# A change to a kernel

A Trainium2 kernel in raw Bass for eight cores. Each change is traced through the code before it is run; then its result is given, and at the end why.

## The inputs

From the reference program:

~~~python
kernel_name = 'mk_seq_postln_d1_jaxref_r4_e8eba2'
~~~

The reference program's inputs, by name, type and shape, before any split over the cores:

~~~text
L0_attn_x: float32 [1, 4096, 512]
L0_attn_Wq: float32 [512, 512]
L0_attn_Wk: float32 [512, 512]
L0_attn_Wv: float32 [512, 512]
L0_attn_Wg: float32 [512, 512]
L0_attn_Wp: float32 [512, 512]
L0_ffn_W_up: float32 [2048, 512]
L0_ffn_W_gate: float32 [2048, 512]
L0_ffn_W_down: float32 [512, 2048]
~~~

## The kernel

This version passes the check below. Parts that the changes do not touch are left out, as marked.

~~~python
from contextlib import ExitStack
import numpy as np
import concourse.bass as bass
import concourse.mybir as mybir
from concourse.alu_op_type import AluOpType as ALU
ACT = mybir.ActivationFunctionType
AX = mybir.AxisListType
F32 = mybir.dt.float32
F32R = mybir.dt.float32r
F16 = mybir.dt.float16
F8 = mybir.dt.float8e4
P = 128
CORES = 8
TOKENS, D, E = 4096, 512, 2048
KT = D // P
ET = E // P
OWN = TOKENS // CORES
TT = OWN // P
PREFIX = (TOKENS - OWN) // P
BLOCK_OF_CORE = (7, 5, 2, 0, 6, 4, 3, 1)
FIRST = 4
PAIRS = (PREFIX - FIRST) // 2
HALF = D // 2
X_SLOTS = 2
KV_SLOTS = 4
T_SLOTS = 4
PIECE = 1024
MATS = 3
PER_MAT = D * E // (P * PIECE)
PIECES = MATS * PER_MAT
# ... lines 31 to 37 stand in the diff
LAST_PARTS = [slice(0, D - P), slice(D - P, D)]
ROW_SCALE = 64.0
H_SCALE = 8.0
RMS_EPS = float(np.finfo(np.float32).eps)
LN_EPS = 1e-5
NORM_FLOOR = 1e-30
QUANT_EPS = 1e-8
V_, K_ = range(2)
UP, GATE = range(2)
PARTS = ((0, 0), (0, 1), (1, 0))
EARLY = [("fv", t) for t in range(FIRST)] + [("fk", t) for t in range(FIRST)]
PLAIN = [(kind, c) for c in range(FIRST, FIRST + 2) for kind in ("pk", "pv")]
OWNED = [(kind, m) for kind in ("k", "v", "q", "g", "s") for m in range(4)]
FULL = EARLY + PLAIN + OWNED
# ... lines 52 to 59 left out
ORDER_FULL = {use: n + 1 for n, use in enumerate(FULL)}
# ... lines 61 to 67 left out
PRODUCTS = ("P1", "P2", "P6", "P7", "P5", "P3", "P4")
A11, A12, A22, S1, S2, S3, S4 = range(7)
T1, T2, T3, T4 = range(4)
# ... lines 71 to 102 left out
def coded(t):
    return CODE_ORDER.index(t) + 1
# ... lines 105 to 116 left out
def build(nc, x_first, x_rows, x_pairs, x_own_t, x_own_rows, w_vk, w_late, w_ffn, out):
    ctx = ExitStack()
    def sem(name):
        return ctx.enter_context(nc.semaphore(name))
    def sb(name, shape, dt, where=ctx):
        return where.enter_context(nc.sbuf_tensor(name, shape, dt))
    def overlay(*lives):
        made = []
        for n, life in enumerate(lives):
            stack = ctx if n == len(lives) - 1 else ExitStack()
            made.append([sb(*buffer, stack) for buffer in life])
            if stack is not ctx:
                stack.close()
        return made
    causal = sb("causal", [P, P], F32)
    ident = sb("ident", [P, P], F32)
    ones = sb("ones", [P, P], F32)
    warm = sb("warm", [P, 1], F32)
    minus_half = sb("minus_half", [P, FIRST], F32)
    minus_one = sb("minus_one", [P, 2], F32)
    norm = sb("norm", [P, PREFIX], F32R)
    rest = sb("rest", [P, PREFIX], F32)
    ident_r = sb("ident_r", [P, P], F32R)
    ssq = sb("ssq", [P, PREFIX], F32)
    rms = sb("rms", [P, PREFIX], F32)
    ssq_own = sb("ssq_own", [P, TT], F32)
    rms_own = sb("rms_own", [P, TT], F32)
    asum = sb("asum", [P, PIECES], F32)
    msum = sb("msum", [P, MATS], F32)
    msum_all = sb("msum_all", [P, MATS], F32)
    scale = sb("scale", [P, MATS], F32)
    thr = sb("thr", [P, MATS], F32)
    nthr = sb("nthr", [P, MATS], F32)
    ffn_scale = sb("ffn_scale", [P, 6], F32)
    stats = sb("stats", [P, TT, 6], F32)
    ln = sb("ln", [P, TT, 2], F32)
    rstd = sb("rstd", [P, TT], F32)
    shift = sb("shift", [P, TT], F32)
    stats2 = sb("stats2", [P, TT + 1, 6], F32)
    ln2 = sb("ln2", [P, TT, 2], F32)
    rstd2 = sb("rstd2", [P, TT], F32)
    (raw_vk, raw_first), (_, stage_e), (codes,) = overlay(
# ... lines 159 to 165 stand in the diff
        [("w_t_high", [P, 4, 2, D], F32), ("t_raw", [P, 4, 2, D], F32)],
        [("w_t", [P, 2, 4, 2, D], F32R)],
        [("w_q", [P, 2, KT, D], F32R), ("w_g", [P, 2, KT, D], F32R)],
        [("kv", [P, 2, KT, D], F32R)],
        [("hT", [P, 2, ET, OWN], F16)])
    (rows,), (late,) = overlay(
        [("rows", [P, X_SLOTS, 2, D], F32)],
        [("late", [P, LATE_SLOTS, 2, D], F32)])
# ... lines 174 to 184 stand in the diff
        [("x_early", [P, 2, KT, FIRST * P], F32R)],
        [("x_odd_rest", [P, 10, HALF], F32), ("odd_raw", [P, 4, HALF], F32)],
        [("x_odd", [P, 2, 7, HALF], F32R), ("stage_s", [P, PIECE], F32)],
        [("gate_place", [P, KT, OWN], F32), ("stage_c", [P, 2, PIECE], F32)],
        [("gateT", [P, KT, OWN], F32), ("sT", [P, 2, (4 + 3 + 2 + 1) * P], F32R)])
    (u32, y32, yT, silu_u, h32), (kT, v_own), (kv_parts,) = overlay(
        [("u32", [P, TT, D], F32), ("y32", [P, TT, D], F32), ("yT", [P, 2, KT, OWN], F16), ("silu_u", [P, 2, OWN], F32),
# ... lines 192 to 198 stand in the diff
    below = sb("below", [P, PIECE], F16)
# ... lines 200 to 205 stand in the diff
        return x_odd if q % 2 else x_even
    def combined_raw(q):
        return odd_raw if q % 2 else even_raw
    def slot_of_piece(s):
        if s < RESIDENT:
            return stage_r[:, s, :]
        if s < STREAM:
            return stage_e[:, (s - RESIDENT + 2) % SPARE, :]
        if s == STREAM:
            return stage_s[:]
        return stage_d[:] if s == STREAM + 3 else stage_c[:, s - STREAM - 1, :]
    def bank(use):
        kind, n = use
        if kind == "fk":
            return state[n]
        if kind == "fv":
            return work[n]
        if use in PLAIN:
            return work[PLAIN.index(use)]
        return work[(ORDER_OWN[use] + 3) % 4]
    bank_x, bank_z = work[0], work[2]
    def bank_y(q):
        return work[1] if q % 2 else work[3]
    def norm_bank(q):
        return bank_y(q)
    def slot32(use):
        return t32[:, (ORDER_SPLIT[use] - 1) % T_SLOTS, :]
    def columns(use):
        return OWN - P * use[1] if use[0] == "s" else D
    def parts_of(use, part):
# ... lines 236 to 242 left out
        if kind == "s":
            return score_parts(n, part)
        return kv_parts[:, n % KV_SLOTS, kind in ("fv", "pv"), part, :]
    def score_parts(j, part):
        first = sum(OWN - P * i for i in range(j))
        return sT[:, part, first:first + OWN - P * j]
    warm_ready, ones_ready, consts_ready, fill_done = (sem(n) for n in ("warm_ready", "ones_ready", "consts_ready", "fill_done"))
    first_loaded = [sem(f"first_loaded{k}") for k in range(KT)]
    vk_loaded = [[sem(f"vk_loaded{k}_{n}") for n in range(2)] for k in range(KT)]
    x_loaded = [sem(f"x_loaded{s}") for s in range(X_SLOTS)]
    rows_loaded = [sem(f"rows_loaded{s}") for s in range(X_SLOTS)]
    piece_loaded = [sem(f"piece_loaded{s}") for s in range(STREAM + 4)]
    traw_ready, thi_ready, tlo_ready = sem("traw_ready"), sem("thi_ready"), sem("tlo_ready")
    norm_ready, rest_ready, norms_spread, inverse_ready, ident_ready = (sem(n) for n in ("norm_ready", "rest_ready", "norms_spread", "inverse_ready", "ident_ready"))
    x_scaled, combined = sem("x_scaled"), sem("combined")
    product_done, snapshot_taken, quarter_added, quarter_silu = (
        sem(n) for n in ("product_done", "snapshot_taken", "quarter_added", "quarter_silu"))
    late_loaded = [sem(f"late_loaded{s}") for s in range(LATE_SLOTS)]
    rows_own_loaded = sem("rows_own_loaded")
    firsthi_ready, firstlo_ready = sem("firsthi_ready"), sem("firstlo_ready")
    whi_ready, wlo_ready, latehi_ready, latelo_ready = (sem(n) for n in ("whi_ready", "wlo_ready", "latehi_ready", "latelo_ready"))
    ssq_own_ready, ms_own_ready, rms_own_ready, row_spread, rms_row_ready = (
        sem(n) for n in ("ssq_own_ready", "ms_own_ready", "rms_own_ready", "row_spread", "rms_row_ready"))
    bank_full, bank_read, bank_scaled, function_done = (sem(n) for n in ("bank_full", "bank_read", "bank_scaled", "function_done"))
    masked, hi_ready, lo_ready = sem("masked"), sem("hi_ready"), sem("lo_ready")
    ssq_ready, rms_eps_ready, rms_ready = sem("ssq_ready"), sem("rms_eps_ready"), sem("rms_ready")
    xhi_ready, xlo_ready = sem("xhi_ready"), sem("xlo_ready")
    chunk_done, state_done = sem("chunk_done"), sem("state_done")
    abs_done, msum_ready, msum_all_ready, thr_ready = (sem(n) for n in ("abs_done", "msum_ready", "msum_all_ready", "thr_ready"))
    small, scales_ready = sem("small"), sem("scales_ready")
    below_ready, piece_coded = sem("below_ready"), sem("piece_coded")
    kvhi_ready, kvlo_ready = sem("kvhi_ready"), sem("kvlo_ready")
    o_done, gated, oghi_ready, oglo_ready = (sem(n) for n in ("o_done", "gated", "oghi_ready", "oglo_ready"))
# ... lines 276 to 281 stand in the diff
        sem(n) for n in ("z_ready", "stats2_ready", "mean2_ready", "centred", "var2_ready", "rstd2_ready"))
    out_ready, last_half_ready, out_stored = sem("out_ready"), sem("last_half_ready"), sem("out_stored")
    def wait_bank_read(engine, use):
        if use[0] == "n":
            engine.wait_ge(rms_row_ready, 1)
        elif scaled(use):
            engine.wait_ge(bank_scaled, ORDER_COLUMNS[use])
        else:
            engine.wait_ge(bank_read, ORDER_ROWS[use])
    def wait_rows(engine, n):
        engine.wait_ge(rows_loaded[n % X_SLOTS], 16 * (n // X_SLOTS + 1))
# ... lines 293 to 298 left out
    block = ctx.enter_context(nc.Block())
    @block.sync
    def _(sp):
# ... lines 302 to 309 left out
        def load_piece(n):
            t, slot = LOADS[n]
            if earlier_in_slot(n):
                before = earlier_in_slot(n)[-1]
                old = LOADS[before][0]
                if last_load(old) == before:
                    sp.wait_ge(piece_coded, coded(old))
# ... lines 317 to 342 left out
        sp.wait_ge(bank_full, len(EARLY))
# ... lines 344 to 362 left out
        sp.wait_ge(product_done, product(PAIRS - 1, "P4"))
# ... lines 364 to 374 left out
        for tt in range(TT - 1):
            sp.wait_ge(out_ready, tt + 1)
            sp.dma_start(out[tt], y32[:, tt, :]).then_inc(out_stored, 16)
        for done, half in zip(((out_ready, TT), (last_half_ready, 1)), LAST_PARTS):
# ... lines 379 to 382 left out
    def _(pe):
        def passes(dst, lhs, rhs, start, stop):
            for n, (a, b) in enumerate(PARTS):
                mm = pe.matmul(dst, lhs(a), rhs(b), start=start and n == 0, stop=stop and n == 2, skip_group_check=True)
# ... lines 387 to 399 left out
        def early(kind, n, k, parts):
            for t in range(FIRST):
                for a, b in parts:
                    mm = pe.matmul(bank((kind, t))[:], x_early[:, a, k, t * P:(t + 1) * P], w_kv[:, n, b, k, :],
# ... lines 404 to 406 left out
        def project(kind, n, c):
            pe.wait_ge(bank_read, ORDER_ROWS["fv", PLAIN.index((kind, c))])
            for k in range(KT):
                tile = k if c == FIRST else KT + (k + 2) % KT
                block, first = tile // 2, tile % 2 * P
                mm = passes(bank((kind, c))[:], lambda a: x_even[:, a, block, first:first + P],
                            lambda b: w_kv[:, n, b, k, :], k == 0, k == KT - 1)
            mm.then_inc(bank_full, 1)
        def multiply(q, dst, block, other, start=True):
            for k in range(2):
                mm = passes(dst[:], lambda a: x_parts(q)[:, a, block, k * P:(k + 1) * P], lambda b: other(b, k), start and k == 0, k == 1)
# ... lines 418 to 424 left out
        def spread_norms(q):
# ... lines 426 to 433 left out
            for n, c in enumerate(chunks_of(q)):
                mm = pe.matmul(norm_bank(q)[:, n * P:(n + 1) * P], norm[:, c:c + 1].broadcast_to((P, P)), ident_r[:], start=n == 0,
                               stop=True, skip_group_check=True)
            mm.then_inc(norms_spread, 1)
        def add_to_state(c, tiles=range(KT)):
# ... lines 439 to 441 left out
            for t in tiles:
                mm = passes(state[t][:], lambda a: kv_parts[:, c % KV_SLOTS, 0, a, t * P:(t + 1) * P],
# ... lines 444 to 481 left out
        def own_transposed(kind, weight, m, needed=None):
            free_bank((kind, m))
            for k in range(KT):
                if needed is not None and m == 0:
                    pe.wait_ge(latelo_ready, needed + k // 2 + 1)
                mm = passes(bank((kind, m))[:], lambda a: weight[:, a, k, m * P:(m + 1) * P], lambda b: x_own[:, b, k, :],
                            k == 0, k == KT - 1)
            mm.then_inc(bank_full, 1)
        def own_v(t):
            free_bank(("v", t))
            for k in range(KT):
                mm = passes(bank(("v", t))[:], lambda a: x_own[:, a, k, t * P:(t + 1) * P], lambda b: w_kv[:, V_, b, k, :],
                            k == 0, k == KT - 1)
            mm.then_inc(bank_full, 1)
        def scores(j):
            free_bank(("s", j))
            for m in range(KT):
                if j == 0:
                    pe.wait_ge(lo_ready, ORDER_SPLIT["q", m])
                mm = passes(bank(("s", j))[:, 0:OWN - P * j], lambda a: kT[:, a, m, j * P:(j + 1) * P],
# ... lines 502 to 506 left out
        def own_values(m):
            for j in range(TT):
                if m == 0:
                    pe.wait_ge(lo_ready, ORDER_SPLIT["s", j])
                mm = passes(state[m][:, j * P:OWN], lambda a: v_own[:, j, a, m * P:(m + 1) * P],
# ... lines 512 to 514 left out
        for _ in range(WARM_UP):
# ... lines 516 to 542 left out
        for t in range(TT):
            mm = pe.matmul(bank(("n", 0))[:, t * P:(t + 1) * P], rms_own[:, t:t + 1].broadcast_to((P, P)), ident[:], start=t == 0,
                           stop=True, skip_group_check=True)
        mm.then_inc(row_spread, 1)
# ... lines 547 to 565 left out
        def project_out(tt, k):
            mm = passes(work[tt][:], lambda a: ogT[:, a, k, tt * P:(tt + 1) * P], lambda b: w_out[:, b, k, :],
                        k == 0, k == KT - 1)
            if k == KT - 1:
                mm.then_inc(wp_done, 1)
        def transpose_y(tt):
            pe.wait_ge(y_ready, tt + 1)
            for k in range(KT):
                mm = pe.transpose(work[tt][:, k * P:(k + 1) * P], y32[:, tt, k * P:(k + 1) * P], ident[:])
            mm.then_inc(yT_done, 1)
        pe.wait_ge(latelo_ready, LATE)
        for k in range(KT - 1):
            pe.wait_ge(oglo_ready, k + 1)
# ... lines 579 to 581 left out
        pe.wait_ge(oglo_ready, KT)
        for tt in range(2):
# ... lines 584 to 592 left out
        def expand(t, which, first=0, last=TT - 1):
            dst, done = (state[t % 2], up_done) if which == UP else (state[2 + t % 2], gate_done)
            cols = slice(first * P, (last + 1) * P)
            for k in range(KT):
                for part in range(2):
                    mm = pe.matmul(dst[:, cols], codes[:, which * ET + t, k * P:(k + 1) * P], yT[:, part, k, cols],
                                   start=part == 0 and k == 0, stop=part == 1 and k == KT - 1, skip_group_check=True)
            if last == TT - 1:
                mm.then_inc(done, 1)
        def contract(t, dst, tt, cols=slice(0, D)):
            for part in range(2):
                mm = pe.matmul(dst, hT[:, part, t, tt * P:(tt + 1) * P], codes[:, 2 * ET + t, cols],
                               start=t == 0 and part == 0, stop=t == ET - 1 and part == 1, skip_group_check=True)
            if t == ET - 1:
                mm.then_inc(down_done, 1)
        def expand_some(tt, *some):
            pe.wait_ge(yTlo_ready, tt + 1)
            for t, which in some:
                expand(t, which, tt, tt)
        expand_some(0, (0, UP), (0, GATE), (1, UP), (1, GATE))
        transpose_y(2)
        expand_some(1, (0, UP), (0, GATE), (1, UP))
        transpose_y(3)
        expand_some(1, (1, GATE))
        expand_some(2, (0, UP), (0, GATE), (1, UP))
# ... lines 618 to 637 stand in the diff
    @block.scalar
    def _(act):
        def split_early(k):
            act.wait_ge(first_loaded[k], 16)
            act.activation(x_early[:, 0, k, :], raw_first[:, k, :], ACT.Copy).then_inc(firsthi_ready, 1)
            for n in (V_, K_):
                act.wait_ge(vk_loaded[k][n], 16)
                act.activation(w_kv[:, n, 0, k, :], raw_vk[:, k, n, :], ACT.Copy).then_inc(whi_ready, 1)
        def split_late(n):
            wait_late(act, n)
            ks = slice(2 * (n % 2), 2 * (n % 2) + 2)
            if n < WQ:
                act.wait_ge(piece_coded, max(coded(t) for t, slot in LOADS if slot < RESIDENT and last_load(t) == LOADS.index((t, slot))))
                dst = x_own[:, 0, ks, :]
            elif n < WP:
                act.wait_ge(product_done, product(PAIRS - 1, "P4"))
                dst = (w_q if n < WG else w_g)[:, 0, ks, :]
            else:
                act.wait_ge(bank_full, ORDER_FULL["v", TT - 1])
                dst = w_out[:, 0, ks, :]
            act.activation(dst, late[:, n % LATE_SLOTS], ACT.Copy).then_inc(latehi_ready, 1)
        def function_of(use):
            kind, n = use
            if kind == "g":
                wait_bank_read(act, use)
                act.activation(gateT[:, n, :], gateT[:, n, :], ACT.Tanh, scale=0.5).then_inc(function_done, 1)
                return
            e, cols = ORDER_SPLIT[use], columns(use)
            if scaled(use):
                wait_bank_read(act, use)
                act.activation(slot32(use), slot32(use), ACT.Silu).then_inc(function_done, 1)
                act.wait_ge(function_done, ORDER_COLUMNS[use])
            else:
                act.wait_ge(bank_full, ORDER_FULL[use])
                if e > T_SLOTS:
                    act.wait_ge(lo_ready, e - T_SLOTS)
                if kind == "s":
                    act.activation(slot32(use)[:, 0:cols], bank(use)[:, 0:cols], ACT.Copy).then_inc(bank_read, 1)
                    act.wait_ge(masked, n + 1)
                else:
                    act.wait_ge(*((rms_own_ready, 1) if kind == "v" else (rms_ready, 1 if n < FIRST else 2)))
                    norms = rms_own if kind == "v" else rms
                    act.activation(slot32(use), bank(use)[:], ACT.Silu, scale=norms[:, n:n + 1]).then_inc(bank_read, 1)
# ... lines 681 to 687 left out
            elif kind == "q":
                act.wait_ge(product_done, product(PAIRS - 1, "P4"))
            elif kind == "s":
                act.wait_ge(piece_coded, PIECES)
            act.activation(parts_of(use, 0), slot32(use)[:, 0:cols], ACT.Copy).then_inc(hi_ready, 1)
        def silu_of(q, which):
            use = quarters(q)[which]
            act.wait_ge(rest_ready, q)
            if which == V_A:
                act.wait_ge(product_done, product(q, "P3"))
                act.wait_ge(lo_ready, ORDER_SPLIT[use] - T_SLOTS)
                src = bank_y(q)[:]
            else:
                act.wait_ge(quarter_added, added(q, which))
                src = slot32(use)
            act.activation(slot32(use), src, ACT.Silu, scale=rest[:, use[1]:use[1] + 1]).then_inc(quarter_silu, 1)
        def high_of(q, which):
            use = quarters(q)[which]
            act.wait_ge(quarter_silu, quarter(q, which))
            act.wait_ge(chunk_done, use[1] - KV_SLOTS + 1)
            act.activation(parts_of(use, 0), slot32(use), ACT.Copy).then_inc(hi_ready, 1)
        def keep(q, name, dst):
# ... lines 710 to 716 left out
            act.activation(dst[:], bank_y(q)[:], ACT.Copy).then_inc(snapshot_taken, 1)
# ... lines 718 to 823 left out
        for t in range(KT):
            act.wait_ge(state_done, t + 1)
            act.wait_ge(bank_full, ORDER_FULL["q", KT - 1])
            act.activation(kv[:, 0, t, :], state[t][:], ACT.Copy).then_inc(kvhi_ready, 1)
# ... lines 828 to 830 left out
            function_of(("s", j))
        for n in range(2):
            split_late(WP + n)
        for m in range(KT):
            act.wait_ge(gated, m + 1)
            act.activation(ogT[:, 0, m, :], t32[:, m, :], ACT.Copy).then_inc(oghi_ready, 1)
        def norm_y(tt):
            act.wait_ge(shift_ready, tt + 1)
            act.activation(y32[:, tt, :], u32[:, tt, :], ACT.Identity, scale=rstd[:, tt:tt + 1],
                           bias=shift[:, tt:tt + 1]).then_inc(y_ready, 1)
        def high_y(tt):
# ... lines 842 to 858 stand in the diff
        act.activation(last, last, ACT.Copy, scale=rstd2[:, TT - 1:TT]).then_inc(last_half_ready, 1)
    @block.vector
    def _(dve):
        def low_early(k):
            dve.wait_ge(firsthi_ready, k + 1)
            dve.tensor_tensor(x_early[:, 1, k, :], raw_first[:, k, :], x_early[:, 0, k, :].bitcast(F32),
                              ALU.subtract).then_inc(firstlo_ready, 1)
            for n in (V_, K_):
                dve.wait_ge(whi_ready, 2 * k + n + 1)
                dve.tensor_tensor(w_kv[:, n, 1, k, :], raw_vk[:, k, n, :], w_kv[:, n, 0, k, :].bitcast(F32),
                                  ALU.subtract).then_inc(wlo_ready, 1)
        def low_late(n):
            ks = slice(2 * (n % 2), 2 * (n % 2) + 2)
            dst = x_own if n < WQ else w_q if n < WG else w_g if n < WP else w_out
            dve.wait_ge(latehi_ready, n + 1)
            dve.tensor_tensor(dst[:, 1, ks, :], late[:, n % LATE_SLOTS], dst[:, 0, ks, :].bitcast(F32),
                              ALU.subtract).then_inc(latelo_ready, 1)
        def scale_bank(use):
            kind, n = use
            dve.wait_ge(bank_full, ORDER_FULL[use])
            if kind != "g":
                dve.wait_ge(lo_ready, ORDER_SPLIT[use] - T_SLOTS)
            dve.tensor_tensor(gateT[:, n, :] if kind == "g" else slot32(use), bank(use)[:], rms_row[:],
                              ALU.mult).then_inc(bank_scaled, 1)
        def low_part(use):
            kind, n = use
            e, cols = ORDER_SPLIT[use], columns(use)
            if kind == "s":
                wait_bank_read(dve, use)
                diagonal = slot32(use)[:, 0:P]
                dve.tensor_tensor(diagonal, diagonal, causal[:], ALU.mult).then_inc(masked, 1)
            dve.wait_ge(hi_ready, e)
            dve.tensor_tensor(parts_of(use, 1), slot32(use)[:, 0:cols], parts_of(use, 0).bitcast(F32),
                              ALU.subtract).then_inc(lo_ready, 1)
        def low_plain():
            dve.wait_ge(xhi_ready, 1)
            hi = x_even[:, 0, 0:4, :].bitcast(F32)
            dve.tensor_tensor(x_even[:, 1, 0:4, :], x_raw[:, 0].rearrange("p c (b k) t -> p (c b) (k t)", b=2), hi,
                              ALU.subtract).then_inc(xlo_ready, 1)
        def scale_x(q):
# ... lines 899 to 902 left out
            dve.tensor_tensor(raw, raw, norms, ALU.mult).then_inc(x_scaled, 1)
        def combine_x(q):
            raw = x_raw[:, q % X_SLOTS].rearrange("p c k t -> p (c k t)")
            a11, a12, a22, a21 = (raw[:, n * HALF:(n + 1) * HALF] for n in range(4))
            s1, s2, s3, s4 = (combined_raw(q)[:, n - S1, :] for n in (S1, S2, S3, S4))
            if q == 1:
                dve.wait_ge(bank_full, len(EARLY))
            elif q == 2:
                dve.wait_ge(bank_full, len(EARLY) + len(PLAIN))
            else:
                dve.wait_ge(product_done, product(q - 2, "P4"))
            dve.wait_ge(x_scaled, q)
            dve.tensor_tensor(s1, a22, a21, ALU.add).then_inc(combined, 1)
            dve.tensor_tensor(s3, a11, a21, ALU.subtract).then_inc(combined, 1)
            dve.wait_ge(combined, 4 * q - 3)
            dve.tensor_tensor(s2, s1, a11, ALU.subtract).then_inc(combined, 1)
            dve.wait_ge(combined, 4 * q - 1)
            dve.tensor_tensor(s4, a12, s2, ALU.subtract).then_inc(combined, 1)
        def low_x(q):
            dve.wait_ge(xhi_ready, x_split(q) - 1)
            raw = x_raw[:, q % X_SLOTS].rearrange("p c (b k) t -> p (c b) (k t)", b=2)
            dve.tensor_tensor(x_parts(q)[:, 1, 0:3, :], raw[:, 0:3, :], x_parts(q)[:, 0, 0:3, :].bitcast(F32),
                              ALU.subtract).then_inc(xlo_ready, 1)
        def low_combined(q):
            dve.wait_ge(xhi_ready, x_split(q))
            dve.tensor_tensor(x_parts(q)[:, 1, 3:7, :], combined_raw(q)[:], x_parts(q)[:, 0, 3:7, :].bitcast(F32),
                              ALU.subtract).then_inc(xlo_ready, 1)
        def low_t(n):
            dve.wait_ge(traw_ready, 4)
            dve.wait_ge(thi_ready, n + 1)
            dve.tensor_tensor(w_t[:, 1, n], t_raw[:, n], w_t[:, 0, n].bitcast(F32), ALU.subtract).then_inc(tlo_ready, 1)
        def add_up(q, which):
            use = quarters(q)[which]
            kept, src, name = {K_A: (of_p1_p5, bank_x, "P2"), V_B: (of_p1_p5, bank_z, "P7"), K_B: (of_p6, bank_z, "P4")}[which]
            dve.wait_ge(snapshot_taken, snapshot(q, {K_A: "P1", V_B: "P5", K_B: "P6"}[which]))
            dve.wait_ge(product_done, product(q, name))
            dve.wait_ge(lo_ready, ORDER_SPLIT[use] - T_SLOTS)
            dve.tensor_tensor(slot32(use), src[:], kept[:], ALU.add).then_inc(quarter_added, 1)
# ... lines 941 to 1060 left out
        for t in range(KT):
            dve.wait_ge(kvhi_ready, t + 1)
            dve.tensor_tensor(kv[:, 1, t, :], state[t][:], kv[:, 0, t, :].bitcast(F32), ALU.subtract).then_inc(kvlo_ready, 1)
# ... lines 1064 to 1073 left out
        for m in range(KT):
            dve.wait_ge(o_done, m + 1)
            dve.wait_ge(function_done, len(BY_COLUMNS))
            dve.scalar_tensor_tensor(out=t32[:, m, :], in0=gateT[:, m, :], scalar=1.0, in1=state[m][:],
                                     op0=ALU.add, op1=ALU.mult).then_inc(gated, 1)
            dve.wait_ge(oghi_ready, m + 1)
            dve.tensor_tensor(ogT[:, 1, m, :], t32[:, m, :], ogT[:, 0, m, :].bitcast(F32), ALU.subtract).then_inc(oglo_ready, 1)
        def add_residual(tt):
            dve.wait_ge(wp_done, tt + 1)
            dve.scalar_tensor_tensor(out=u32[:, tt, :], in0=work[tt][:], scalar=0.5, in1=rows_own[:, tt, :],
                                     op0=ALU.mult, op1=ALU.add).then_inc(u_ready, 1)
# ... lines 1085 to 1087 left out
            dve.bn_aggr(ln[:, tt, :], stats[:, tt, :]).then_inc(mean_ready, 1)
        def low_y(tt):
            dve.wait_ge(yThi_ready, tt + 1)
            hi = yT[:, 0, :, tt * P:(tt + 1) * P]
            dve.scalar_tensor_tensor(out=yT[:, 1, :, tt * P:(tt + 1) * P], in0=work[tt][:].rearrange("p (k t) -> p k t", k=KT),
                                     scalar=ROW_SCALE, in1=hi, op0=ALU.mult, op1=ALU.subtract).then_inc(yTlo_ready, 1)
        dve.wait_ge(rows_own_loaded, 16)
        for tt in range(3):
            add_residual(tt)
        low_y(0)
        add_residual(3)
# ... lines 1099 to 1106 stand in the diff
                dve.wait_ge(hlo_ready, t)
            dve.scalar_tensor_tensor(out=h32[:], in0=silu_u[:, t % 2, :], scalar=ffn_scale[:, 1:2], in1=state[2 + t % 2][:],
# ... lines 1109 to 1114 stand in the diff
            dve.scalar_tensor_tensor(out=z, in0=src, scalar=ffn_scale[:, 2:3], in1=z,
                                     op0=ALU.mult, op1=ALU.add).then_inc(z_ready, 1)
            dve.wait_ge(z_ready, n + 1)
            dve.bn_stats(stats2[:, n, :], z).then_inc(stats2_ready, 1)
        def norm_out(tt, parts, cols):
            dve.wait_ge(stats2_ready, tt + parts)
            dve.bn_aggr(ln2[:, tt, :], stats2[:, tt:tt + parts, :].rearrange("p n s -> p (n s)")).then_inc(mean2_ready, 1)
            dve.wait_ge(mean2_ready, tt + 1)
            dve.tensor_scalar(ln2[:, tt, 1:2], ln2[:, tt, 1:2], LN_EPS, None, ALU.add).then_inc(var2_ready, 1)
            if cols.stop < D:
                left = y32[:, tt, cols.stop:D]
                dve.tensor_scalar(left, left, ln2[:, tt, 0:1], None, ALU.subtract).then_inc(centred, 1)
            dve.wait_ge(rstd2_ready, tt + 1)
            dve.tensor_scalar(y32[:, tt, cols], y32[:, tt, cols], ln2[:, tt, 0:1], rstd2[:, tt:tt + 1], ALU.subtract,
                              ALU.mult).then_inc(out_ready, 1)
        for tt in range(TT - 1):
            add_ffn(tt, work[tt][:], tt, slice(0, D))
            norm_out(tt, 1, slice(0, D))
        for n, half in enumerate(LAST_PARTS):
            add_ffn(TT - 1 + n, LAST_BANKS[n][:, 0:half.stop - half.start], TT - 1, half)
        norm_out(TT - 1, len(LAST_PARTS), LAST_PARTS[0])
    @block.gpsimd
    def _(pool):
# ... lines 1138 to 1145 left out
        def rms_of(first, last, done):
            cols = slice(first, last)
            pool.wait_ge(ssq_ready, last)
            pool.tensor_scalar(ssq[:, cols], ssq[:, cols], 1.0 / D, RMS_EPS, ALU.mult, ALU.add).then_inc(rms_eps_ready, 1)
            pool.wait_ge(rms_eps_ready, done)
            pool.tensor_tensor(rms[:, cols], ssq[:, cols], minus_half[:, 0:last - first], ALU.pow).then_inc(rms_ready, 1)
        def norms_of(q):
            first, last = FIRST + 2 * q, FIRST + 2 * q + 2
# ... lines 1154 to 1160 left out
            pool.tensor_tensor(rest[:, cols], rest[:, cols], rms[:, cols], ALU.mult).then_inc(rest_ready, 1)
        def combine_weights():
            top, bottom = ([raw_vk[:, 2 * n:2 * n + 2, which, :] for which in (K_, V_)] for n in range(2))
            pool.wait_ge(wlo_ready, 2 * KT)
            t1, t2, t3, t4 = (t_raw[:, n] for n in range(4))
            pool.tensor_tensor(t1, top[1], top[0], ALU.subtract).then_inc(traw_ready, 1)
            pool.tensor_tensor(t3, bottom[1], top[1], ALU.subtract).then_inc(traw_ready, 1)
            rms_of(FIRST, FIRST + 2, 2)
            pool.wait_ge(traw_ready, 1)
            pool.tensor_tensor(t2, bottom[1], t1, ALU.subtract).then_inc(traw_ready, 1)
            norms_of(1)
            pool.wait_ge(traw_ready, 3)
            pool.tensor_tensor(t4, bottom[0], t2, ALU.subtract).then_inc(traw_ready, 1)
# ... lines 1174 to 1177 left out
        rms_of(0, FIRST, 1)
        combine_weights()
        for q in range(2, PAIRS):
            norms_of(q)
            for m in SUMMED_IN:
                if SUMMED_IN[m] + 2 == q:
                    pool.wait_ge(msum_ready, m + 1)
                    pool.partition_all_reduce(msum_all[:, m:m + 1], msum[:, m:m + 1], P, bass.bass_isa.ReduceOp.add).then_inc(msum_all_ready, 1)
        pool.wait_ge(ssq_own_ready, TT)
        pool.tensor_scalar(ssq_own[:], ssq_own[:], 1.0 / D, RMS_EPS, ALU.mult, ALU.add).then_inc(ms_own_ready, 1)
        pool.wait_ge(ms_own_ready, 1)
# ... lines 1189 to 1194 stand in the diff
            pool.wait_ge(var_ready, tt + 1)
# ... lines 1196 to 1201 stand in the diff
    ctx.close()
def kernel(**inputs):
    import concourse.bacc as bacc
    from concourse.bass_utils import run_bass_kernel_spmd
    f = {n: np.asarray(a) for n, a in inputs.items()}
    def contraction_first(w):
        o, i = w.shape
        return w.T.reshape(i // P, P, o).transpose(1, 0, 2)
    w_vk = np.ascontiguousarray(np.stack([contraction_first(f[f"L0_attn_W{n}"]).transpose(1, 0, 2) for n in "vk"], 1))
    w_late = np.ascontiguousarray(np.concatenate(
        [contraction_first(f[f"L0_attn_W{n}"]).reshape(P, KT // 2, 2, D).transpose(1, 0, 2, 3) for n in "qgp"]))
    mats = [contraction_first(f[f"L0_ffn_W_{n}"]).reshape(P, KT, ET, P).transpose(0, 2, 1, 3).reshape(P, PER_MAT, PIECE)
# ... lines 1214 to 1218 left out
    def x_of(block):
        own = x[block * OWN:(block + 1) * OWN]
        earlier = np.zeros((PREFIX * P, D), x.dtype)
        count = block * OWN
        earlier[slice(0, count) if block >= CORES // 2 else slice(PREFIX * P - count, PREFIX * P)] = x[:count]
        first, pairs = earlier[:FIRST * P], earlier[FIRST * P:].reshape(PAIRS, 2, P, KT, P).transpose(0, 4, 1, 3, 2)
        pairs = np.stack([pairs[:, :, 0], pairs[:, :, 1, [2, 3, 0, 1]]], 2)
        return {"x_first": np.ascontiguousarray(first.T.reshape(KT, P, FIRST * P)),
                "x_rows": np.ascontiguousarray(rows_in_pairs(earlier)),
                "x_pairs": np.ascontiguousarray(pairs),
                "x_own_t": np.ascontiguousarray(own.T.reshape(KT // 2, 2, P, OWN).transpose(0, 2, 1, 3)),
                "x_own_rows": np.ascontiguousarray(own.reshape(TT, P, D).transpose(1, 0, 2))}
    in_maps = [{**x_of(block), "w_vk": w_vk, "w_late": w_late, "w_ffn": w_ffn} for block in BLOCK_OF_CORE]
# ... lines 1232 to 1238 left out
~~~

## The check

Each version is built for the chip and then run in the instruction-level simulator with its race detector on. The run must end, and the outputs must be finite and agree with the reference within bounds. A version can fail by a data race, a semaphore race, a deadlock, NaN or inf, wrong values, a read of memory that it has not written, or a refusal by the build. The simulator fills memory that was never written with NaN and refuses most reads of bytes that still belong to an earlier tile. The race detector takes semaphore waits and drains, with what follows from them, as order. Queue order serves between TensorE's matmuls and transposes, except in the row-tile case below; on another engine it does not order a compute instruction's write after an earlier compute instruction's read, whatever the distance. It also counts as data races, when nothing orders them, two engines on one PSUM bank and 32-partition quadrant, reads included; two matmuls from different row tiles of one tiling mode into one bank and quadrant; and two Pool instructions in which different Q7 cores both read or both write the same 16 partitions, the cores being counted from each operand's start partition. A wait on an engine's compute instruction covers its earlier compute instructions. Most reads of SBUF or PSUM bytes last written under another tensor's name are refused, padding included.

## Change 1, to the kernel above

~~~diff
--- before.py
+++ after.py
@@ -31,7 +31,10 @@
 RESIDENT = 4
 SPARE = 4
 WARM_UP = 9
-TAIL = 8
+TAIL = 11
+WHOLE = 4
+FFN_PAIRS = (ET - WHOLE) // 2
+CONTRACT_IN = {0: 0, 1: 1, 2: 2, 4: 3, FFN_PAIRS: 4}
 LATE_SLOTS = 2
 XO, WQ, WG, WP = 0, 2, 4, 6
 LATE = 8
@@ -159,7 +162,9 @@
         [("raw_vk", [P, KT, 2, D], F32), ("raw_first", [P, KT, FIRST * P], F32)],
         [("codes_first", [P, PER_MAT, PIECE], F8), ("stage_e", [P, SPARE, PIECE], F32)],
         [("codes", [P, MATS * ET, D], F8)])
-    (w_kv,), (ogT, w_out) = overlay(
+    (u_pair, g_pair, h_pair, of_f1, of_f6, of_f5), (w_kv,), (ogT, w_out) = overlay(
+        [("u_pair", [P, 2, 2, OWN], F32), ("g_pair", [P, 2, 2, OWN], F32), ("h_pair", [P, 2, OWN], F32), ("of_f1", [P, D], F32),
+         ("of_f6", [P, 2, D], F32), ("of_f5", [P, D], F32)],
         [("w_kv", [P, 2, 2, KT, D], F32R)],
         [("ogT", [P, 2, KT, OWN], F32R), ("w_out", [P, 2, KT, D], F32R)])
     (_, t_raw), (w_t,), (w_q, w_g), (kv,), (hT,) = overlay(
@@ -174,11 +179,13 @@
     (x_raw,), (rows_own,) = overlay(
         [("x_raw", [P, X_SLOTS, 2, KT, P], F32)],
         [("rows_own", [P, TT, D], F32)])
-    (_, even_raw), (x_even,), (qT,) = overlay(
+    (_, even_raw), (x_even,), (qT,), (y_columns, y_t) = overlay(
         [("x_even_rest", [P, 10, HALF], F32), ("even_raw", [P, 4, HALF], F32)],
         [("x_even", [P, 2, 7, HALF], F32R)],
-        [("qT", [P, 2, KT, OWN], F32R)])
-    (stage_r,), (x_own,) = overlay(
+        [("qT", [P, 2, KT, OWN], F32R)],
+        [("y_columns", [P, KT, OWN], F32), ("y_t", [P, 2, 4, 2, HALF], F16)])
+    (s_codes,), (stage_r,), (x_own,) = overlay(
+        [("s_codes", [P, 4, ET - WHOLE, HALF], F8)],
         [("stage_r", [P, RESIDENT, PIECE], F32)],
         [("x_own", [P, 2, KT, OWN], F32R)])
     (x_early,), (_, odd_raw), (x_odd, stage_s), (_, stage_c), (gateT, sT) = overlay(
@@ -192,7 +199,7 @@
          ("h32", [P, OWN], F32)],
         [("kT", [P, 2, KT, OWN], F32R), ("v_own", [P, TT, 2, D], F32R)],
         [("kv_parts", [P, KV_SLOTS, 2, 2, D], F32R)])
-    t32 = sb("t32", [P, T_SLOTS, D], F32)
+    (y_t_raw,), (t32,) = overlay([("y_t_raw", [P, 4, 2, HALF], F32)], [("t32", [P, T_SLOTS, D], F32)])
     (of_p1_p5, of_p6), (stage_d,) = overlay(
         [("of_p1_p5", [P, D], F32), ("of_p6", [P, D], F32)],
         [("stage_d", [P, PIECE], F32)])
@@ -200,6 +207,9 @@
     (magnitudes,), (rms_row,) = overlay([("magnitudes", [P, PIECE], F16)], [("rms_row", [P, OWN], F32)])
     state = [ctx.enter_context(nc.psum_tensor(f"state{t}", [P, D], F32)) for t in range(4)]
     work = [ctx.enter_context(nc.psum_tensor(f"work{t}", [P, D], F32)) for t in range(4)]
+    def ffn_banks(s):
+        return state[2 * (s % 2)], state[2 * (s % 2) + 1]
+    ffn_bank_x = work[TT - 1]
     first_late_code = last_load(LATE_CODES[1])
     LAST_BANKS = (work[TT - 1], state[0])
     def x_parts(q):
@@ -276,6 +286,12 @@
     wp_done, u_ready, stats_ready, mean_ready, var_ready, rstd_ready, shift_ready, y_ready = (
         sem(n) for n in ("wp_done", "u_ready", "stats_ready", "mean_ready", "var_ready", "rstd_ready", "shift_ready", "y_ready"))
     yT_done, yThi_ready, yTlo_ready = sem("yT_done"), sem("yThi_ready"), sem("yTlo_ready")
+    y_copied, y_combined, y_thi_ready, y_tlo_ready, s_codes_ready = (
+        sem(n) for n in ("y_copied", "y_combined", "y_thi_ready", "y_tlo_ready", "s_codes_ready"))
+    ffn_done = {name: sem(f"ffn_done_{name}") for name in PRODUCTS}
+    ffn_kept = {name: sem(f"ffn_kept_{name}") for name in ("P1", "P6", "P5")}
+    up0_added, gate1_added, gate0_added, up0_silu, up1_silu = (
+        sem(n) for n in ("up0_added", "gate1_added", "gate0_added", "up0_silu", "up1_silu"))
     up_done, gate_done, down_done = sem("up_done"), sem("gate_done"), sem("down_done")
     silu_ready, h_ready, hhi_ready, hlo_ready = (sem(n) for n in ("silu_ready", "h_ready", "hhi_ready", "hlo_ready"))
     z_ready, stats2_ready, mean2_ready, centred, var2_ready, rstd2_ready = (
@@ -618,20 +634,89 @@
         expand_some(3, (0, UP), (0, GATE))
         expand_some(2, (1, GATE))
         expand_some(3, (1, UP), (1, GATE))
-        for t in range(ET):
-            if t + 2 < ET:
-                pe.wait_ge(h_ready, t + 1)
-                for which in (UP, GATE):
-                    expand(t + 2, which)
-            if t < ET - TAIL:
+        for t in range(WHOLE - 2):
+            pe.wait_ge(h_ready, t + 1)
+            for which in (UP, GATE):
+                expand(t + 2, which)
+        def ffn_multiply(s, name, dst, block, other, start=True):
+            for n in range(2):
+                for k in range(2):
+                    for part in range(2):
+                        first = n == 0 and k == 0 and part == 0
+                        mm = pe.matmul(dst[:, n * HALF:(n + 1) * HALF], block(WHOLE + 2 * s + n, k), other(part, k),
+                                       start=start and first, stop=k == 1 and part == 1, skip_group_check=True)
+            mm.then_inc(ffn_done[name], 1)
+        def code_block(which, half):
+            return lambda t, k: codes[:, which * ET + t, (2 * half + k) * P:(2 * half + k + 1) * P]
+        def code_sum(n):
+            return lambda t, k: s_codes[:, n - S1, t - WHOLE, k * P:(k + 1) * P]
+        def y_block(half, tokens):
+            return lambda part, k: yT[:, part, 2 * half + k, tokens * HALF:(tokens + 1) * HALF]
+        def y_sum(n):
+            return lambda part, k: y_t[:, part, n, k, :]
+        def ffn_first(s):
+            y, _ = ffn_banks(s)
+            if s < 2:
+                pe.wait_ge(*((silu_ready, WHOLE - 1) if s == 0 else (h_ready, WHOLE - 1)))
+            else:
+                pe.wait_ge(up1_silu, s - 1)
+            ffn_multiply(s, "P1", y, code_block(UP, 0), y_block(0, 0))
+        def ffn_second(s):
+            y, z = ffn_banks(s)
+            if s == 0:
+                pe.wait_ge(y_copied, TT)
+            else:
+                pe.wait_ge(up0_added, s)
+            ffn_multiply(s, "P2", ffn_bank_x, code_block(UP, 1), y_block(1, 0))
+            pe.wait_ge(s_codes_ready, 4 * (s + 1))
+            pe.wait_ge(y_tlo_ready, 1)
+            pe.wait_ge(ffn_kept["P1"], s + 1)
+            ffn_multiply(s, "P6", y, code_sum(S2), y_sum(T2), start=False)
+        def ffn_third(s):
+            _, z = ffn_banks(s)
+            pe.wait_ge(y_tlo_ready, 2)
+            if s < 2:
+                pe.wait_ge(*((silu_ready, WHOLE) if s == 0 else (h_ready, WHOLE)))
+            else:
+                pe.wait_ge(gate0_added, s - 1)
+            ffn_multiply(s, "P7", z, code_sum(S3), y_sum(T3))
+        def ffn_fourth(s):
+            y, _ = ffn_banks(s)
+            pe.wait_ge(ffn_kept["P6"], s + 1)
+            ffn_multiply(s, "P5", y, code_sum(S1), y_sum(T1), start=False)
+        def ffn_fifth(s):
+            y, _ = ffn_banks(s)
+            pe.wait_ge(ffn_kept["P5"], s + 1)
+            ffn_multiply(s, "P3", y, code_sum(S4), y_block(1, 1), start=False)
+        def ffn_sixth(s):
+            _, z = ffn_banks(s)
+            pe.wait_ge(gate1_added, s + 1)
+            ffn_multiply(s, "P4", z, code_block(GATE, 1), y_sum(T4), start=False)
+        for s in range(FFN_PAIRS + 1):
+            if s < FFN_PAIRS:
+                ffn_first(s)
+            if s:
+                ffn_fourth(s - 1)
+            if s in CONTRACT_IN:
+                t = CONTRACT_IN[s]
                 pe.wait_ge(hlo_ready, t + 1)
                 for tt in range(TT - 1):
                     contract(t, work[tt][:], tt)
+            if s < FFN_PAIRS:
+                ffn_second(s)
+            if s:
+                ffn_fifth(s - 1)
+            if s < FFN_PAIRS:
+                ffn_third(s)
+            if s:
+                ffn_sixth(s - 1)
         for tt in range(TT - 1):
             for t in range(ET - TAIL, ET):
                 if tt == 0:
                     pe.wait_ge(hlo_ready, t + 1)
                 contract(t, work[tt][:], tt)
+        pe.wait_ge(up0_added, FFN_PAIRS)
+        pe.wait_ge(up1_silu, FFN_PAIRS)
         for dst, half in zip(LAST_BANKS, LAST_PARTS):
             for t in range(ET):
                 contract(t, dst[:, 0:half.stop - half.start], TT - 1, half)
@@ -842,17 +927,70 @@
             act.wait_ge(yT_done, tt + 1)
             act.activation(yT[:, 0, :, tt * P:(tt + 1) * P], work[tt][:].rearrange("p (k t) -> p k t", k=KT), ACT.Copy,
                            scale=ROW_SCALE).then_inc(yThi_ready, 1)
+        def copy_y(tt):
+            act.wait_ge(yTlo_ready, tt + 1)
+            act.activation(y_columns[:, :, tt * P:(tt + 1) * P], work[tt][:].rearrange("p (k t) -> p k t", k=KT), ACT.Copy).then_inc(y_copied, 1)
+        def high_y_t(n):
+            act.wait_ge(y_combined, 3 + n)
+            act.activation(y_t[:, 0, 2 * n:2 * n + 2], y_t_raw[:, 2 * n:2 * n + 2], ACT.Copy, scale=ROW_SCALE).then_inc(y_thi_ready, 1)
         for tt in range(TT):
             norm_y(tt)
             high_y(tt)
+            if tt:
+                copy_y(tt - 1)
+        copy_y(TT - 1)
         act.wait_ge(scales_ready, 3)
-        for t in range(ET):
+        for t in range(WHOLE):
             act.wait_ge(up_done, t + 1)
             if t >= 2:
                 act.wait_ge(h_ready, t - 1)
             act.activation(silu_u[:, t % 2, :], state[t % 2][:], ACT.Silu, scale=ffn_scale[:, 0:1]).then_inc(silu_ready, 1)
             act.wait_ge(h_ready, t + 1)
             act.activation(hT[:, 0, t, :], h32[:], ACT.Copy).then_inc(hhi_ready, 1)
+            if t < 2:
+                high_y_t(t)
+        def ffn_keep(s, name):
+            act.wait_ge(ffn_done[name], s + 1)
+            if name == "P1":
+                dst = of_f1[:]
+                if s:
+                    act.wait_ge(up0_added, s)
+            elif name == "P6":
+                dst = of_f6[:, s % 2]
+                if s > 1:
+                    act.wait_ge(gate0_added, s - 1)
+            else:
+                dst = of_f5[:]
+                if s:
+                    act.wait_ge(gate1_added, s)
+            act.activation(dst, ffn_banks(s)[0][:], ACT.Copy).then_inc(ffn_kept[name], 1)
+        def silu_up0(s):
+            act.wait_ge(up0_added, s + 1)
+            u = u_pair[:, s % 2, :, 0:HALF]
+            act.activation(u, u, ACT.Silu, scale=ffn_scale[:, 0:1]).then_inc(up0_silu, 1)
+        def silu_up1(s):
+            act.wait_ge(ffn_done["P3"], s + 1)
+            if s > 1:
+                act.wait_ge(h_ready, WHOLE + 2 * (s - 1))
+            act.activation(u_pair[:, s % 2, :, HALF:D], ffn_banks(s)[0][:].rearrange("p (n t) -> p n t", n=2), ACT.Silu,
+                           scale=ffn_scale[:, 0:1]).then_inc(up1_silu, 1)
+        def high_pair(s):
+            act.wait_ge(h_ready, WHOLE + 2 * (s + 1))
+            act.activation(hT[:, 0, WHOLE + 2 * s:WHOLE + 2 * s + 2, :], h_pair[:], ACT.Copy).then_inc(hhi_ready, 2)
+        for s in range(FFN_PAIRS + 1):
+            if s < FFN_PAIRS:
+                ffn_keep(s, "P1")
+            if s:
+                ffn_keep(s - 1, "P5")
+            if s > 1:
+                high_pair(s - 2)
+            if s < FFN_PAIRS:
+                ffn_keep(s, "P6")
+            if s:
+                silu_up1(s - 1)
+            if s < FFN_PAIRS:
+                silu_up0(s)
+        high_pair(FFN_PAIRS - 1)
         last = y32[:, TT - 1, LAST_PARTS[1]]
         act.wait_ge(centred, 1)
         act.wait_ge(rstd2_ready, TT)
@@ -1099,8 +1237,24 @@
         low_y(1)
         low_y(2)
         low_y(3)
+        def combine_y():
+            dve.wait_ge(y_copied, TT)
+            dve.wait_ge(oglo_ready, KT)
+            (b11, b12), (b21, b22) = ([y_columns[:, 2 * half:2 * half + 2, t * HALF:(t + 1) * HALF] for t in range(2)] for half in range(2))
+            t1, t2, t3, t4 = (y_t_raw[:, n] for n in range(4))
+            dve.tensor_tensor(t1, b12, b11, ALU.subtract).then_inc(y_combined, 1)
+            dve.tensor_tensor(t3, b22, b12, ALU.subtract).then_inc(y_combined, 1)
+            dve.wait_ge(y_combined, 1)
+            dve.tensor_tensor(t2, b22, t1, ALU.subtract).then_inc(y_combined, 1)
+            dve.wait_ge(y_combined, 3)
+            dve.tensor_tensor(t4, b21, t2, ALU.subtract).then_inc(y_combined, 1)
+        def low_y_t(n):
+            dve.wait_ge(y_thi_ready, n + 1)
+            dve.scalar_tensor_tensor(out=y_t[:, 1, 2 * n:2 * n + 2], in0=y_t_raw[:, 2 * n:2 * n + 2], scalar=ROW_SCALE,
+                                     in1=y_t[:, 0, 2 * n:2 * n + 2], op0=ALU.mult, op1=ALU.subtract).then_inc(y_tlo_ready, 1)
+        combine_y()
         dve.wait_ge(scales_ready, 3)
-        for t in range(ET):
+        for t in range(WHOLE):
             dve.wait_ge(silu_ready, t + 1)
             dve.wait_ge(gate_done, t + 1)
             if t:
@@ -1109,6 +1263,51 @@
                                      op0=ALU.mult, op1=ALU.mult).then_inc(h_ready, 1)
             dve.wait_ge(hhi_ready, t + 1)
             dve.tensor_tensor(hT[:, 1, t, :], h32[:], hT[:, 0, t, :], ALU.subtract).then_inc(hlo_ready, 1)
+            if t < 2:
+                low_y_t(t)
+        def in_two(ap):
+            return ap.rearrange("p (n t) -> p n t", n=2)
+        def add_up0(s):
+            if s > 1:
+                dve.wait_ge(h_ready, WHOLE + 2 * (s - 1))
+            dve.wait_ge(ffn_kept["P1"], s + 1)
+            dve.wait_ge(ffn_done["P2"], s + 1)
+            dve.tensor_tensor(u_pair[:, s % 2, :, 0:HALF], in_two(ffn_bank_x[:]), in_two(of_f1[:]), ALU.add).then_inc(up0_added, 1)
+        def add_gate1(s):
+            if s > 1:
+                dve.wait_ge(h_ready, WHOLE + 2 * (s - 1))
+            dve.wait_ge(ffn_kept["P5"], s + 1)
+            dve.wait_ge(ffn_done["P7"], s + 1)
+            dve.tensor_tensor(g_pair[:, s % 2, :, HALF:D], in_two(ffn_banks(s)[1][:]), in_two(of_f5[:]), ALU.add).then_inc(gate1_added, 1)
+        def add_gate0(s):
+            if s > 1:
+                dve.wait_ge(h_ready, WHOLE + 2 * (s - 1))
+            dve.wait_ge(ffn_kept["P6"], s + 1)
+            dve.wait_ge(ffn_done["P4"], s + 1)
+            dve.tensor_tensor(g_pair[:, s % 2, :, 0:HALF], in_two(ffn_banks(s)[1][:]), in_two(of_f6[:, s % 2]), ALU.add).then_inc(gate0_added, 1)
+        def hidden(s):
+            dve.wait_ge(up0_silu, s + 1)
+            dve.wait_ge(up1_silu, s + 1)
+            dve.wait_ge(gate0_added, s + 1)
+            dve.wait_ge(gate1_added, s + 1)
+            if s:
+                dve.wait_ge(hlo_ready, WHOLE + 2 * s)
+            dve.scalar_tensor_tensor(out=h_pair[:], in0=u_pair[:, s % 2], scalar=ffn_scale[:, 1:2], in1=g_pair[:, s % 2],
+                                     op0=ALU.mult, op1=ALU.mult).then_inc(h_ready, 2)
+        def low_pair(s):
+            ts = slice(WHOLE + 2 * s, WHOLE + 2 * s + 2)
+            dve.wait_ge(hhi_ready, WHOLE + 2 * (s + 1))
+            dve.tensor_tensor(hT[:, 1, ts, :], h_pair[:], hT[:, 0, ts, :], ALU.subtract).then_inc(hlo_ready, 2)
+        for s in range(FFN_PAIRS + 2):
+            if s > 1:
+                add_gate0(s - 2)
+                hidden(s - 2)
+            if 0 < s <= FFN_PAIRS:
+                add_gate1(s - 1)
+            if s < FFN_PAIRS:
+                add_up0(s)
+            if s > 1:
+                low_pair(s - 2)
         def add_ffn(n, src, tt, cols):
             z = y32[:, tt, cols]
             dve.wait_ge(down_done, n + 1)
@@ -1189,6 +1388,21 @@
         pool.tensor_tensor(rms_own[:], ssq_own[:], minus_half[:], ALU.pow).then_inc(rms_own_ready, 1)
         pool.wait_ge(msum_ready, MATS)
         pool.partition_all_reduce(msum_all[:, MATS - 1:MATS], msum[:, MATS - 1:MATS], P, bass.bass_isa.ReduceOp.add).then_inc(msum_all_ready, 1)
+        def combine_codes(s):
+            ts = slice(WHOLE + 2 * s, WHOLE + 2 * s + 2)
+            (a11, a12), (a21, a22) = ([codes[:, which * ET + ts.start:which * ET + ts.stop, half * HALF:(half + 1) * HALF] for half in range(2)]
+                                      for which in (UP, GATE))
+            s1, s2, s3, s4 = (s_codes[:, n, 2 * s:2 * s + 2, :] for n in range(4))
+            pool.tensor_tensor(s1, a21, a22, ALU.add, saturate=False).then_inc(s_codes_ready, 1)
+            pool.tensor_tensor(s3, a11, a21, ALU.subtract, saturate=False).then_inc(s_codes_ready, 1)
+            pool.wait_ge(s_codes_ready, 4 * s + 1)
+            pool.tensor_tensor(s2, s1, a11, ALU.subtract, saturate=False).then_inc(s_codes_ready, 1)
+            pool.wait_ge(s_codes_ready, 4 * s + 3)
+            pool.tensor_tensor(s4, a12, s2, ALU.subtract, saturate=False).then_inc(s_codes_ready, 1)
+        pool.wait_ge(piece_coded, coded(9))
+        pool.wait_ge(bank_full, ORDER_FULL["g", KT - 1])
+        for s in range(FFN_PAIRS - 2):
+            combine_codes(s)
         for tt in range(TT):
             pool.wait_ge(mean_ready, tt + 1)
             pool.tensor_scalar(ln[:, tt, 1:2], ln[:, tt, 1:2], LN_EPS, None, ALU.add).then_inc(var_ready, 1)
@@ -1196,6 +1410,8 @@
             pool.tensor_tensor(rstd[:, tt:tt + 1], ln[:, tt, 1:2], minus_half[:, 0:1], ALU.pow).then_inc(rstd_ready, 1)
             pool.wait_ge(rstd_ready, tt + 1)
             pool.tensor_scalar(shift[:, tt:tt + 1], ln[:, tt, 0:1], rstd[:, tt:tt + 1], -1.0, ALU.mult, ALU.mult).then_inc(shift_ready, 1)
+        for s in range(FFN_PAIRS - 2, FFN_PAIRS):
+            combine_codes(s)
         for tt in range(TT):
             pool.wait_ge(var2_ready, tt + 1)
             pool.tensor_tensor(rstd2[:, tt:tt + 1], ln2[:, tt, 1:2], minus_half[:, 0:1], ALU.pow).then_inc(rstd2_ready, 1)
~~~

### Trace

1. The hunks, in order.
 - Constants: TAIL 8→11, WHOLE=4, FFN_PAIRS=6, CONTRACT_IN {0:0,1:1,2:2,4:3,6:4}.
 - SBUF lives: u_pair, g_pair, h_pair and of_f1/f6/f5 go over w_kv/ogT/w_out. y_columns and y_t go over x_even/qT, s_codes over stage_r/x_own, y_t_raw over t32.
 - PSUM names: ffn_banks (state) and ffn_bank_x = work[3].
 - Semaphores: 20 new ones.
 - PE: whole expansion for t<4, then seven products per pair, contracts interleaved.
 - ACT: copy_y, high_y_t, snapshots, silus, high_pair.
 - DVE: combine_y, low_y_t, the adds, hidden, low_pair.
 - Pool: combine_codes around the LN loop.

2. Space. The new first life is 8192+8192+4096+2048+4096+2048 = 28672 B, under 32768. y_columns+y_t is 8192+8192 = 16384, equal to qT. s_codes is 4·12·256 = 12288, under 16384. y_t_raw is 8192, equal to t32. `overlay` leaves the last life allocated, and it is the largest or equal each time. No growth.

3. Algebra. Token halves give columns, UP/GATE give rows. Bank y holds P1, then +P6 = U2, +P5 = U4, +P3 = up for tokens 1. `add_up0` gives P2+P1. `add_gate1` gives P7+U4, which is C22. t4 is b21−t2, the negated form, so P7+P4+U2 is C21. The indices agree: code_sum uses n−S1 with S1=3 → 0, and s_codes is unpacked s1,s2,s3,s4 as 0..3. y_sum uses T1..T4 = 0..3, matching y_t_raw. Ternary codes bound S1 by 2, S2 by 3, S4 by 4, all exact in FP8. T is scaled by ROW_SCALE for high and low alike, as yT is. Values agree.

4. s_codes waits `bank_full, ORDER_FULL["g", KT - 1]`; x_own is read on PE by k,v,q,g only, and g3 is the last of these. y_columns is written after yTlo_ready, which follows yT_done on PE and hence the score matmuls that read qT. y_t_raw is written after oglo_ready KT, and each low op followed oghi, so both readers of t32 are done. of_f1 is written after ffn_done P1, behind all projections reading w_out; u_pair after P2, behind ogT's readers. Each part of them is written before it is read.

5. Does contract(0) at s=0 overwrite work[0..2] while copy_y reads them? It precedes the `y_copied` wait. It does wait hlo_ready 1; DVE gives that after hhi_ready 1, which ACT issues after copy_y(3), and combine_y also waited for y_copied 4. That chain orders the banks. P2(0) on work[3] waits y_copied 4 itself.

6. State banks on hand-over. s=0: y=state0, last read by silu t=2, wait silu_ready 3; z=state1, silu t=3, wait silu_ready 4. s=1: y=state2, read by h t=2, wait h_ready 3; z=state3, wait h_ready 4. s≥2: y waits up1_silu s−1 (pair s−2), z waits gate0_added s−1 (pair s−2). Within a pair, P6 waits kept P1, P5 waits kept P6, P3 waits kept P5, and P4 waits gate1_added. P2 waits up0_added s. Every reader and writer of each bank is ordered.

7. Accumulate bits: `start and first` fires once, at n=0,k=0,part=0, clearing the bank. n=1 then finds clear bits and overwrites. P6, P5, P3, P4 pass start=False and add onto set bits, as the Trainium skill's PSUM page states under its accumulation rule.

8. SBUF slots. Pair s=2 reuses slot 0: add_up0, add_gate1, add_gate0 and silu_up1 wait h_ready 4+2(s−1)=6, given by hidden(0). of_f1 waits up0_added s, of_f5 gate1_added s, of_f6 slot s%2 gate0_added s−1. h_pair at s=1 waits hlo_ready 6, given by low_pair(0), which follows high_pair(0). Last: s=5 gives h_ready 16 and hlo_ready 16. These close.

9. Same-engine dependencies. t2 waits y_combined 1, and t4 waits 3, where t1,t3,t2 are finished. high_y_t(0) waits 3 (t1,t2), high_y_t(1) waits 4. Pool's s2 waits 4s+1 and s4 waits 4s+3. Every operand starts at partition 0, so core splits agree.

10. Could the three queues lock? Trip s=3. PE P1(3) needs silu_up1(1), in ACT trip 2, behind high_pair(0), which needs hidden(0) in DVE trip 2. That needs P4(0) from PE trip 1 and silu_up1(0) from ACT trip 1. P5(2) needs kept P6(2), ACT trip 2. P7(3) needs add_gate0(1), DVE trip 3, from P4(1) in PE trip 2. P4(2) needs add_gate1(2), DVE trip 3, from kept P5(2), ACT trip 3, and P5(2) is already issued. silu_up0(3) needs add_up0(3), which comes after add_gate1(2) and needs P2(3). No arrow points forward in PE order. Trip 0: P6 needs y_tlo 1, produced after whole tile 0. Trip 6: contract(4) needs hlo 5, and low_pair(0) ran in DVE trip 2. Drain: high_pair(5) needs hidden(5), DVE trip 7, from P4(5).

11. ACT's y loop: copy_y(1) waits yTlo 2 after high_y(2). transpose_y(2) needs expand_some(0) before it and y_ready 3 from norm_y(2), and DVE's low_y(1) needs wp_done 4, whose projections precede the expansion. No cycle appears. Pool's four early code pairs wait on nothing from the LN stage.

12. Contracts: t=0..4 in the trips, 5..15 in the tail (16−11=5), each once. The last banks are work[3] and state0. `up0_added` 6 covers work[3]; `up1_silu` 6 covers state0, last used by pair 4.

13. Does `coded(9)` cover every up and gate piece? Pairs 0..3 read up pieces 2..5 and gate 10..13, the last two pairs 6,7 and 14,15. CODE_ORDER is among the left-out lines. The stage_e life covers the bytes of pieces 8 to 23, so a reordered schedule with 9 late is possible, but the printed lines do not settle it.

14. Legality. Each DVE add has one PSUM input. Pool touches SBUF only. FP8 code against F16 y repeats the operand types of `expand`. The +2 increments on h_ready, hhi_ready and hlo_ready each stem from one engine. The Trainium skill's overview states compute semaphores increment by 1, which leaves some doubt; every wait met by them (5 to 16) is nonetheless served correctly. `saturate=False` is a builder argument not shown.

15. Weighing: no ordering or value fault is found. The riskiest new access is contract(0) against copy_y on work[0..2], closed by `pe.wait_ge(hlo_ready, t + 1)` through hhi_ready. Residual risk lies in the coverage of coded(9) and the builder's acceptance of the +2 and of `saturate`. The forecast is that the version passes.

Verdict before the run: it passes the check (chance of passing: 77 in 100).

### Result

The version passed the check. It also gave the right result on a Trainium2 chip.

## Why change 1 passed

A near version failed with a data race:

~~~text
RaceCondition: Single-core race (core 0)
WRITE(stage_r) without proper synchronization with prior op READ(x_early) which is DVE instruction #5, but this WRITE is only synchronized with DVE instructions through #2. The current op is SDMA packets on HWDGE queue of SP (qSPDynamicHW) engines 0,1,2,3,4,5,6,7,8,9,10,11,12,13,14,15 (#21 on engine 0).
Prior Instruction I-3550 : DVE TensorTensor wait:S[firsthi_ready]>=1 out=[dt.float32r@x_early_set+2048:[[4096, 128], [1, 512]]] in=[dt.float32@raw_first_set:[[2048, 128], [1, 512]], dt.float32@x_early_set:[[4096, 128], [1, 512]]] op=AluOpType.subtract  update:S[firstlo_ready]++1
[cut]
~~~

From that version to this one (the hunks that bear on the fault; 3 others are left out):

~~~diff
--- before.py
+++ after.py
@@ -163,9 +163,9 @@
         [("codes_first", [P, PER_MAT, PIECE], F8), ("stage_e", [P, SPARE, PIECE], F32)],
         [("codes", [P, MATS * ET, D], F8)])
-    (w_kv,), (ogT, w_out), (u_pair, g_pair, h_pair, of_f1, of_f6, of_f5) = overlay(
+    (u_pair, g_pair, h_pair, of_f1, of_f6, of_f5), (w_kv,), (ogT, w_out) = overlay(
+        [("u_pair", [P, 2, 2, OWN], F32), ("g_pair", [P, 2, 2, OWN], F32), ("h_pair", [P, 2, OWN], F32), ("of_f1", [P, D], F32),
+         ("of_f6", [P, 2, D], F32), ("of_f5", [P, D], F32)],
         [("w_kv", [P, 2, 2, KT, D], F32R)],
-        [("ogT", [P, 2, KT, OWN], F32R), ("w_out", [P, 2, KT, D], F32R)],
-        [("u_pair", [P, 2, 2, OWN], F32), ("g_pair", [P, 2, 2, OWN], F32), ("h_pair", [P, 2, OWN], F32), ("of_f1", [P, D], F32),
-         ("of_f6", [P, 2, D], F32), ("of_f5", [P, D], F32)])
+        [("ogT", [P, 2, KT, OWN], F32R), ("w_out", [P, 2, KT, D], F32R)])
     (_, t_raw), (w_t,), (w_q, w_g), (kv,), (hT,) = overlay(
         [("w_t_high", [P, 4, 2, D], F32), ("t_raw", [P, 4, 2, D], F32)],
@@ -185,8 +185,8 @@
         [("qT", [P, 2, KT, OWN], F32R)],
         [("y_columns", [P, KT, OWN], F32), ("y_t", [P, 2, 4, 2, HALF], F16)])
-    (stage_r,), (x_own,), (s_codes,) = overlay(
+    (s_codes,), (stage_r,), (x_own,) = overlay(
+        [("s_codes", [P, 4, ET - WHOLE, HALF], F8)],
         [("stage_r", [P, RESIDENT, PIECE], F32)],
-        [("x_own", [P, 2, KT, OWN], F32R)],
-        [("s_codes", [P, 4, ET - WHOLE, HALF], F8)])
+        [("x_own", [P, 2, KT, OWN], F32R)])
     (x_early,), (_, odd_raw), (x_odd, stage_s), (_, stage_c), (gateT, sT) = overlay(
         [("x_early", [P, 2, KT, FIRST * P], F32R)],
~~~

The version could most easily have broken on space. `overlay` closes every life except the last (`stack = ctx if n == len(lives) - 1`), so only the last life reserves bytes, and it must be the largest. This rule comes from the code.

The near version put `s_codes` last. It holds 4·12·256 = 12288 bytes per partition, while `stage_r` and `x_own` hold 16384. The next overlay, which begins with `x_early`, therefore started 4096 bytes before their end. `stage_r` slot 3 occupies bytes 12288 to 16384, which became the first 4096 bytes of `x_early`.

The message names exactly this pair: a DMA write of `stage_r` against a DVE read of `x_early`. The read covers 512 floats from offset 0, which is 2048 bytes inside the shared region. The message does not name the slot, but by the byte counts slot 3 is the only one that shares bytes with `x_early`. No wait pairs the two, because they were meant to be separate memory.

The passing version lists `s_codes` first and leaves `x_own` last. It does the same for the `w_kv` overlay: the new buffers total 28672 bytes against 32768 for `w_out` with `ogT`. Last, as in the near version, they exposed 4096 bytes to the next overlay; the printed part of the message does not report that collision.

With the order right, the remaining reuse is in time. For example, `s_codes` waits for `bank_full` of `("g", KT - 1)` before it overwrites `x_own`.

The trace in hindsight. The forecast was right. Step 2 decided it: it states that the last life stays allocated, and sums 28672 against 32768 and 12288 against 16384. Steps 6, 8 and 10 close the bank hand-overs, slot reuse and queue order, and their counts hold on recount. Step 13 rested on the left-out `CODE_ORDER`, and step 11 partly on left-out projection lines. The pass settles the doubts about `coded(9)`, `saturate=False` and the increments of 2 for the check; the correct chip run adds that this program worked there.

To carry over. When a new buffer set joins an overlay whose helper keeps only the last life allocated, sum every life in bytes and check that the last is at least as large as each other; otherwise the next allocation overlaps the tail of the longer ones.
